# A change to a kernel

A Trainium2 kernel in raw Bass. Each change is traced through the code before it is run; then its result is given, and at the end why.

## The inputs

The reference program's inputs, by name, type and shape:

~~~text
x: float32 [4, 1024, 256]
cond_1024: float32 [4, 256]
ctx_1024: float32 [4, 77, 256]
L0_xcond_w_ada: float32 [256, 2304]
L0_xcond_b_ada: float32 [2304]
L0_xcond_w_qkv: float32 [256, 768]
L0_xcond_b_qkv: float32 [768]
L0_xcond_w_so: float32 [256, 256]
L0_xcond_b_so: float32 [256]
L0_xcond_w_q: float32 [256, 256]
L0_xcond_b_q: float32 [256]
L0_xcond_w_kv: float32 [256, 512]
L0_xcond_b_kv: float32 [512]
L0_xcond_w_co: float32 [256, 256]
L0_xcond_b_co: float32 [256]
L0_xcond_w_m1: float32 [256, 2048]
L0_xcond_b_m1: float32 [2048]
L0_xcond_w_m2: float32 [1024, 256]
L0_xcond_b_m2: float32 [256]
L1_xcond_ln_gamma: float32 [256]
L1_xcond_ln_beta: float32 [256]
L1_xcond_Wq: float32 [256, 256]
L1_xcond_Wk: float32 [256, 256]
L1_xcond_Wv: float32 [256, 256]
L1_xcond_router_W: float32 [768, 3]
L1_xcond_router_b: float32 [3]
L1_xcond_e_w1: float32 [3, 768, 512]
L1_xcond_e_b1: float32 [3, 512]
L1_xcond_e_w2: float32 [3, 512, 256]
L1_xcond_e_b2: float32 [3, 256]
L1_xcond_gate_w1: float32 [768, 256]
L1_xcond_gate_b1: float32 [256]
L1_xcond_gate_w2: float32 [256, 256]
L1_xcond_gate_b2: float32 [256]
L1_xcond_out_w: float32 [256, 256]
L1_xcond_out_b: float32 [256]
~~~

## The kernel

This version passes the check below. Parts that the changes do not touch are left out, as marked.

~~~python
from contextlib import ExitStack
import concourse.bass as bass
from concourse import mybir
F32 = mybir.dt.float32
BF16 = mybir.dt.bfloat16
ALU = mybir.AluOpType
ACT = mybir.ActivationFunctionType
AX = mybir.AxisListType
P = 128
NB, L, C = 4, 1024, 256
CB = C // P
WIN, SHIFT = 128, 64
TILES = 2
UT = TILES * WIN
UNITS = L // UT
H, D = 16, 16
SLOTS, PAIR, PAR = 4, 2, 2
HPS = PAIR * PAR
LC = 77
DV = D + 1
HID = 1024
HJ = HID // P
E = 3
RH = 2 * C
RB = RH // P
W1N = E * RH + C
W1B = W1N // P
EPS0, EPS1 = 1e-6, 1e-5
KNOCKED = -3.0e38
KNOCKED_BELOW = -2.9e38
_slots = ["s0", "p0", "s1", "p1"]
_cross = ["c0", "c1", "y0", "y1"]
BANK_JOBS = [
# ... lines 34 to 41 stand in the diff
]
JOB = {name: (bank, i + (len(jobs) if name == "h10" else 0), len(jobs))
       for bank, jobs in enumerate(BANK_JOBS) for i, name in enumerate(jobs)}
COLS = {}
_n = 0
for _name, _k in (("ada", 9 * CB), ("qkv", 3 * CB), ("q", CB), ("kv", 2 * CB), ("m1", 2 * HJ), ("gamma", CB),
                  ("beta", CB), ("e_b1", E * RB), ("gate_b1", CB), ("cond", NB * CB), ("e_b2", E * CB)):
    COLS[_name] = _n
    _n += _k
NCOL = _n
FIRST_ORDER = ["h00", "h01", "h10", "h11", "h20", "h21", "hg"]
TANH_ORDER = [f"m{j}" for j in range(HJ)] + FIRST_ORDER
TOPK_PER_UNIT = TILES * SLOTS * 4 * HPS
BIAS = ["so", "co", "mo", "e0", "e1", "e2", "g2"]
STEPS_A, STEPS_B = 2, 5
def topk_base(t, s):
    return (t * SLOTS + s) * 4 * HPS
def tb_of(name):
    return 1 - TANH_ORDER.index(name) % 2
def bass_pixart_experts(nc, x, cond, ctx_in, w_ada, b_ada, w_qkv, b_qkv, w_so, b_so, w_q, b_q, w_kv, b_kv,
# ... lines 62 to 66 left out
    with ExitStack() as stack:
# ... lines 68 to 75 left out
        Wkv = sb("Wkv", [P, CB, 2 * C])
# ... lines 77 to 85 left out
        MT = sb("MT", [P, CB, C])
        Wv1 = sb("Wv1", [P, CB, C])
        ident = sb("ident", [P, P])
        cols = sb("cols", [P, NCOL])
# ... lines 90 to 105 left out
        ctx_sb = sb("ctx_sb", [LC, C])
        ctxT = sb("ctxT", [P, CB, LC])
        kc = sb("kc", [P, PAR, CB, LC])
        vc = sb("vc", [LC, H, DV])
        vT1 = sb("vT1", [P, CB, LC])
        GpR = sb("GpR", [P, CB, LC + E])
        Vp = sb("Vp", [LC, W1N + E])
# ... lines 113 to 126 left out
        keys_or_knocked = sb("keys_or_knocked", [P, H * LC])
        km = keys_or_knocked[:, 0:PAR * CB * UT].rearrange("p (e f t) -> p e f t", e=PAR, f=CB)
        K = keys_or_knocked[:, 0:H * LC].rearrange("p (h c) -> p h c", h=H)
        va = sb("va", [P, TILES, H, DV])
        rmax = sb("rmax", [P, TILES, H])
        prob_or_scores = sb("prob_or_scores", [P, TILES * H * LC])
        prob = prob_or_scores[:, 0:H * P].rearrange("p (s i k) -> p s i k", s=SLOTS, i=HPS)
        S = prob_or_scores[:, :].rearrange("p (t h c) -> p t h c", t=TILES, h=H)
        probT = sb("probT", [P, SLOTS, HPS, P])
        rsum = sb("rsum", [P, TILES, H])
# ... lines 137 to 139 left out
        Dx = sb("Dx", [P, TILES, H, LC])
        M1 = sb("M1", [P, TILES, H, 8])
        M2 = sb("M2", [P, H, 8])
# ... lines 143 to 167 left out
        rows = Vp[0:NB, 0:len(BIAS) * C].rearrange("b (n c) -> b n c", n=len(BIAS))
# ... lines 169 to 177 left out
        psum = [stack.enter_context(nc.psum_tensor(f"bank{i}", [P, 512], F32)) for i in range(8)]
# ... lines 179 to 197 left out
        fullA, readA, doneA, gatedA = sem("prepA_full"), sem("prepA_read"), sem("prepA_done"), sem("gatedA")
        fullB, readB, doneB, gatedB = sem("prepB_full"), sem("prepB_read"), sem("prepB_done"), sem("gatedB")
# ... lines 200 to 205 left out
        def wait_drained(eng, name, u):
            bank, i, n = JOB[name]
            eng.wait_ge(drained[bank], u * n + (i + 2))
# ... lines 209 to 211 left out
        def alone(eng):
            eng.sem_inc(passed, 1)
        def bank_of(name):
            return psum[JOB[name][0]]
        HEADS = [(s, j, e) for s in range(SLOTS) for j in range(PAIR) for e in range(PAR)]
# ... lines 217 to 228 left out
        def part_loads(dst, part):
            k = slice(part * CB, (part + 1) * CB)
            return [(dst[:, :, e * RH:(e + 1) * RH], ew1[e][:, k, :]) for e in range(E)] + \
                   [(dst[:, :, E * RH:W1N], gw1[:, k, :])]
# ... lines 233 to 238 left out
        wa_loads = [(Wso[:, :, :], blocks(w_so)), (Wco[:, :, :], blocks(w_co)), (Wqkv[:, :, :], blocks(w_qkv)),
                    (Wkv[:, :, :], blocks(w_kv)), (Wq2[:, :, :], blocks(w_q))]
# ... lines 241 to 243 left out
        wb_loads = [(Wm1[:, :, :], blocks(w_m1)), (Wg2[:, :, :], blocks(gate_w2)), (Wv1[:, :, :], blocks(wv1))] + part_loads(W1nx, 0)
        evidence_loads = part_loads(W1ev, 1)
        e2_rows = e_w2.rearrange("e (k p) n -> p (e k) n", p=P)
        FOLD_JOBS = ["G1", "G2", "G3", "M0", "M1", "r0", "r1", "b01", "b2", "wk", "wq", "MT", "anchor"] + \
# ... lines 248 to 251 left out
        def _(sp):
# ... lines 253 to 268 left out
            def store_y(u):
                r0, r1, r2 = spans(u)
                sp.wait_ge(y_ready, u + 1)
                alone(sp)
# ... lines 273 to 277 left out
            def load_ctx(b):
                sp.dma_start(ctx_sb[:, :], ctx_rows[bass.ds((b & 3) * LC, LC), :]).then_inc(ctx_loaded, 16)
# ... lines 280 to 296 left out
            with sp.Fori(0, NB) as b:
                sp.wait_ge(fullA, b * 3 + 1)
                alone(sp)
                load_ctx(b + 1)
                with sp.Fori(0, UNITS - 1) as r:
                    u = b * UNITS + r
                    wait_drained(sp, "so", u + 1)
                    alone(sp)
# ... lines 305 to 308 left out
                alone(sp)
                load_wm2()
                wait_drained(sp, "so", u + 1)
                alone(sp)
# ... lines 313 to 319 left out
        def _(pe):
            def prep_weights():
                pe.wait_ge(consts, 9)
                pe.wait_ge(cols_loaded, 16 * len(cols_loads))
                pe.transpose(psum[0][:, 0:NCOL], colrows[:, :], ident[0:NCOL, 0:NCOL]).then_inc(init_full, 1)
                pe.wait_ge(silu_ready, 1)
                pe.wait_ge(ada_loaded, 16 * CB)
                for n in range(5):
                    c0, c1 = n * 2 * C, min((n + 1) * 2 * C, 9 * C)
                    for k in range(CB):
                        m = pe.matmul(psum[1 + n][0:NB, 0:c1 - c0], siluT[:, k, :], Wada[k][:, c0:c1], start=(k == 0), stop=(k == CB - 1))
# ... lines 331 to 338 left out
                for n, sec in enumerate((1, 0, 4, 3, 7, 6)):
                    for f in range(CB):
                        m = pe.transpose(psum[7][:, (n * CB + f) * NB:(n * CB + f + 1) * NB], ada[:, sec, f * P:(f + 1) * P], ident[0:NB, 0:NB])
# ... lines 342 to 373 left out
            def fold_expert_biases():
                for name, es in (("b01", (0, 1)), ("b2", (2,))):
                    bk = fold_bank(name)
                    for e in es:
                        for k in range(CB):
                            col = COLS["e_b2"] + e * CB + k
                            m = pe.matmul(bk[0:1, (e % 2) * C:(e % 2 + 1) * C], cols[:, col:col + 1], outw[:, k, :],
                                          start=(k == 0), stop=(k == CB - 1))
                    m.then_inc(fold_full, 1)
            def fold_turn_qk():
                for name, w in (("wk", wk_sb), ("wq", wq_sb)):
                    bk = fold_bank(name)
                    for k in range(CB):
                        for h in range(CB):
                            m = pe.transpose(bk[:, h * C + k * P:h * C + (k + 1) * P], w[:, k, h * P:(h + 1) * P], ident[:, :])
                    m.then_inc(fold_full, 1)
            def fold_qk():
                bk = fold_bank("MT")
# ... lines 392 to 403 left out
                m.then_inc(fold_full, 1)
            def fold_turn_second(e):
                pe.wait_ge(ew2_loaded, 16 if e < 2 else 32)
                src = e * RB if e < 2 else 0
                for h in range(CB):
                    bk = fold_bank(f"t{e}{h}")
                    for k in range(RB):
                        m = pe.transpose(bk[:, k * P:(k + 1) * P], ew2[:, src + k, h * P:(h + 1) * P], ident[:, :])
                    m.then_inc(fold_full, 1)
            def fold_second(e):
                pe.wait_ge(fold_read, FOLD_JOBS.index(f"t{e}1") + 1)
                for k2 in range(RB // 2):
                    bk = fold_bank(f"p{e}{k2}")
                    for k in (2 * k2, 2 * k2 + 1):
                        for h in range(CB):
                            m = pe.matmul(bk[:, (k % 2) * C:(k % 2 + 1) * C], e2T[h][:, k * P:(k + 1) * P], outw[:, h, :],
                                          start=(h == 0), stop=(h == CB - 1))
                    m.then_inc(fold_full, 1)
# ... lines 422 to 456 stand in the diff
                    for h in range(CB):
                        m = pe.matmul(bk[0:LC, c1 - c0:c1 - c0 + E], vT1[:, h, :], Rw[:, CB + h, :],
                                      start=(h == 0), stop=(h == CB - 1))
# ... lines 460 to 469 stand in the diff
                wait_free(pe, name, u)
                bk = bank_of(name)
                for f in range(CB):
                    for k in range(CB):
                        m = pe.matmul(bk[:, f * UT:(f + 1) * UT], w[:, k, c0 + f * P:c0 + (f + 1) * P], src[:, k, :],
                                      start=(k == 0), stop=(k == CB - 1))
                m.then_inc(full[JOB[name][0]], 1)
            def bias_first(name, which):
                i = BIAS.index(which)
                lhsT = ones3 if i >= 3 else chooseB if which == "mo" else chooseA
                pe.matmul(bank_of(name)[:, :], lhsT[:, :], bias3[:, i:i + 1, :].to_broadcast([96, TILES, C]),
                          start=True, stop=False, skip_group_check=True)
            def token_major(name, src, w, nk, last=True):
                bk = bank_of(name)
                for k in range(nk):
                    for t in range(TILES):
                        m = pe.matmul(bk[:, t * C:(t + 1) * C], src[:, k, t * P:(t + 1) * P], w[:, k, :],
                                      start=False, stop=(k == nk - 1), skip_group_check=True)
                m.then_inc(full[JOB[name][0]], 1)
            def a_turn_input(u):
                turn("ln1", xnA, u, normed[0], TILES)
            def a_k(u):
                wait_drained(pe, "ln1", u)
                feature_major("k", Wqkv, C, hA, u)
            def a_q(u):
                feature_major("q", Wqkv, 0, hA, u)
            def a_v(t, u):
                if t == 0:
                    wait_free(pe, "v", u)
                for k in range(CB):
                    m = pe.matmul(bank_of("v")[:, t * C:(t + 1) * C], hA[:, k, t * P:(t + 1) * P], Wqkv[:, k, 2 * C:3 * C],
                                  start=(k == 0), stop=(k == CB - 1))
                if t == TILES - 1:
                    m.then_inc(full[JOB["v"][0]], 1)
            def a_scores(t, s, u):
                if t == 0 and s == 0:
                    wait_drained(pe, "q", u)
                    wait_drained(pe, "k", u)
                wait_free(pe, f"s{t}{s}", u)
                r, w = slice(32 * s, 32 * s + 32), slice(t * P, (t + 1) * P)
                for j in range(PAIR):
                    m = pe.matmul(psum[s][:, j * PAR * P:(j + 1) * PAR * P].rearrange("p (e k) -> p e k", e=PAR), qT[r, j, w], km[r, :, j, w],
                                  start=True, stop=True)
                m.then_inc(full[s], 1)
            def a_turn_probs(t, s, u):
                pe.wait_ge(probs, u * (TILES * SLOTS) + (t * SLOTS + s + 1))
                wait_free(pe, f"p{t}{s}", u)
                for i in range(HPS):
                    m = pe.transpose(psum[s][:, i * P:(i + 1) * P], prob[:, s, i, :], ident[:, :])
                m.then_inc(full[s], 1)
# ... lines 520 to 527 stand in the diff
                    m = pe.matmul(psum[4][:, h * DV:(h + 1) * DV], probT[:, s, i, :], va[:, t, h, :], start=True, stop=True)
                if s == SLOTS - 1:
                    m.then_inc(full[4], 1)
            def a_turn_outputs(name, src, pv, u):
                wait_drained(pe, pv, u)
                wait_free(pe, name, u)
                bk = bank_of(name)
                for f in range(CB):
                    for t in range(TILES):
                        m = pe.transpose(bk[:, f * UT + t * P:f * UT + (t + 1) * P], src[:, t, f * P:(f + 1) * P], ident[:, :])
                m.then_inc(full[JOB[name][0]], 1)
            def a_project(turn_name, src, name, w, u):
                wait_free(pe, name, u)
                bias_first(name, name)
                wait_drained(pe, turn_name, u)
                token_major(name, src, w, CB)
            def a_turn_query(u):
                turn("ln2", xnA, u, normed[1], TILES)
            def a_query(u):
                wait_drained(pe, "ln2", u)
                feature_major("q2", Wq2, 0, hA, u)
            def a_cross_scores(t, s, u):
                if t == 0 and s == 0:
                    wait_drained(pe, "q2", u)
                wait_free(pe, f"c{t}{s}", u)
                r = slice(32 * s, 32 * s + 32)
                for j in range(PAIR):
                    m = pe.matmul(psum[s][:, j * PAR * LC:(j + 1) * PAR * LC].rearrange("p (e k) -> p e k", e=PAR),
                                  q2T[r, j, t * P:(t + 1) * P], kc[r, :, j, :], start=True, stop=True)
                m.then_inc(full[s], 1)
            def a_turn_picked(t, s, u):
# ... lines 559 to 561 left out
                for i in range(HPS):
                    m = pe.transpose(psum[s][0:LC, i * P:(i + 1) * P], Dx[:, t, s * HPS + i, :], ident[:, :])
                m.then_inc(full[s], 1)
            def a_cross_values(t, s, u):
# ... lines 566 to 568 left out
                for i in range(HPS):
                    h = head(s, i)
                    m = pe.matmul(psum[4][:, h * DV:(h + 1) * DV], probT[0:LC, s, i, :], vc[:, h, :], start=True, stop=True)
                if s == SLOTS - 1:
# ... lines 573 to 596 left out
            def b_proto_scores(u):
                wait_drained(pe, "ln4", u)
                wait_free(pe, "ps", u)
                for t in range(TILES):
                    for k in range(CB):
                        m = pe.matmul(psum[7][:, t * (LC + E):(t + 1) * (LC + E)], nxT[:, k, t * P:(t + 1) * P], GpR[:, k, :],
                                      start=(k == 0), stop=(k == CB - 1))
                m.then_inc(full[7], 1)
            def b_turn_weights(u):
                pe.wait_ge(proto_steps, u * 3 + 3)
                wait_free(pe, "wt", u)
                for t in range(TILES):
                    m = pe.transpose(bank_of("wt")[0:LC, t * P:(t + 1) * P], pw[:, t, :], ident[:, :])
                m.then_inc(full[JOB["wt"][0]], 1)
            def b_router(u):
                wait_free(pe, "rt", u)
                for t in range(TILES):
                    m = pe.matmul(psum[7][:, t * E:(t + 1) * E], wT[:, t * P:(t + 1) * P], Vp[:, W1N:W1N + E], start=True, stop=True)
                m.then_inc(full[7], 1)
            def b_first_nx(name, c0, u):
                wait_free(pe, name, u)
                for n in range(2):
                    for k in range(CB):
                        pe.matmul(bank_of(name)[:, n * UT:(n + 1) * UT], W1nx[:, k, c0 + n * P:c0 + (n + 1) * P], nxT[:, k, :],
                                  start=(n == 0 and k == 0), stop=False, skip_group_check=True)
            def b_first_evidence(name, c0, u):
                if name == FIRST_ORDER[0]:
                    wait_drained(pe, "wt", u)
                for n in range(2):
                    m = pe.matmul(bank_of(name)[:, n * UT:(n + 1) * UT], Vp[:, c0 + n * P:c0 + (n + 1) * P], wT[:, :],
                                  start=False, stop=True, skip_group_check=True)
                m.then_inc(full[JOB[name][0]], 1)
            def b_first(name, c0, u):
                b_first_nx(name, c0, u)
                b_first_evidence(name, c0, u)
            def b_second(e, blocks_, u):
                name = f"e{e}"
                for k in blocks_:
                    if k == 0:
                        wait_free(pe, name, u)
                        bias_first(name, name)
                    if k % 2 == 0:
                        pe.wait_ge(gated, u * len(FIRST_ORDER) + (2 * e + k // 2 + 1))
                    for t in range(TILES):
                        m = pe.matmul(psum[7][:, t * C:(t + 1) * C], hE[:, e % 2, k, t * P:(t + 1) * P], W2p[:, e * RB + k, :],
                                      start=False, stop=(k == RB - 1), skip_group_check=True)
                    if k == RB - 1:
                        m.then_inc(full[7], 1)
            def b_gate(u):
                wait_free(pe, "g2", u)
                bias_first("g2", "g2")
                pe.wait_ge(gated, u * len(FIRST_ORDER) + len(FIRST_ORDER))
                token_major("g2", gs, Wg2, CB)
            def first_unit(u):
                pe.wait_ge(init_read, 9)
                a_turn_input(u)
                context_turned(0)
                a_k(u)
                a_q(u)
                context_keys(0)
# ... lines 657 to 662 stand in the diff
                for s in range(SLOTS):
                    a_turn_probs(0, s, u)
                fold_gates(2)
# ... lines 666 to 672 stand in the diff
                for s in range(SLOTS):
                    a_turn_probs(1, s, u)
                fold_mlp_gates(1)
                for s in range(SLOTS):
                    a_values(1, s, u)
                fold_router()
                a_turn_outputs("o1", on, "pv1", u)
                fold_expert_biases()
                pe.wait_ge(prepared, 1)
                pe.wait_ge(gatedA, 4)
                a_project("o1", oT, "so", Wso_g, u)
                fold_turn_qk()
                fold_qk()
                a_turn_query(u)
                a_query(u)
                for t in range(TILES):
                    for s in range(SLOTS):
                        a_cross_scores(t, s, u)
                fold_anchor()
                fold_turn_second(0)
                for s in range(SLOTS):
                    a_turn_picked(0, s, u)
                fold_second(0)
                for s in range(SLOTS):
                    a_cross_values(0, s, u)
                fold_turn_second(1)
                fold_second(1)
                fold_turn_second(2)
                for s in range(SLOTS):
                    a_turn_picked(1, s, u)
                fold_second(2)
                for s in range(SLOTS):
                    a_cross_values(1, s, u)
                a_turn_input(u + 1)
                a_turn_outputs("o2", on2, "xv1", u)
                a_project("o2", oT2, "co", Wco_g, u)
                pe.wait_ge(wb_loaded, 16 * (len(wb_loads) + len(evidence_loads)))
                pe.wait_ge(prepared_b, 1)
            def both(ua, ub, first=None, last=None):
                a_k(ua)
# ... lines 713 to 724 stand in the diff
                    prep_b_evidence(first, 0)
                    prep_b_evidence(first, 1)
                if last is not None:
                    context_keys(last)
                a_v(0, ua)
                if first is not None:
                    prep_b_evidence(first, 2)
                    prep_b_evidence(first, 3)
                if last is not None:
# ... lines 734 to 748 stand in the diff
                a_turn_probs(0, 2, ua)
                a_turn_probs(0, 3, ua)
                a_scores(1, 0, ua)
                b_hidden(2, ub)
                a_scores(1, 1, ua)
                if first is not None:
                    pe.wait_ge(gatedB, first * HJ + HJ)
                b_down(0, ub)
                a_scores(1, 2, ua)
                a_scores(1, 3, ua)
                b_down(1, ub)
                b_hidden(3, ub)
                a_values(0, 0, ua)
                a_values(0, 1, ua)
                b_hidden(4, ub)
                a_values(0, 2, ua)
                a_values(0, 3, ua)
                b_down(2, ub)
# ... lines 767 to 777 left out
                a_turn_outputs("o1", on, "pv1", ua)
# ... lines 779 to 788 left out
                for s in range(SLOTS):
# ... lines 790 to 795 left out
                b_proto_scores(ub)
                b_first_nx("h00", 0, ub)
                b_first_nx("h01", 2 * P, ub)
                b_turn_weights(ub)
                b_first_evidence("h00", 0, ub)
                b_router(ub)
                b_first_evidence("h01", 2 * P, ub)
                b_first("h10", RH, ub)
                b_second(0, (0, 1), ub)
                b_first("h11", RH + 2 * P, ub)
                b_second(0, (2, 3), ub)
                for s in range(SLOTS):
                    a_turn_picked(0, s, ua)
                b_first("h20", 2 * RH, ub)
                a_cross_values(0, 0, ua)
                a_cross_values(0, 1, ua)
                b_second(1, (0, 1), ub)
                a_cross_values(0, 2, ua)
# ... lines 814 to 829 stand in the diff
                a_project("o2", oT2, "co", Wco_g, ua)
            prep_weights()
            first_unit(0)
            with pe.Fori(0, NB) as b:
                both(b * UNITS + 1, b * UNITS, first=b)
                with pe.Fori(1, UNITS - 1) as r:
                    u = b * UNITS + r
                    both(u + 1, u)
                both(b * UNITS + UNITS, b * UNITS + (UNITS - 1), last=b + 1)
        @block.scalar
        def _(act):
            def copy_job(dst, name, u, view=None):
                wait_full(act, name, u)
                act.activation(dst, bank_of(name)[:, :] if view is None else view, ACT.Copy).then_inc(drained[JOB[name][0]], 1)
            def modulate(dst, name, u, scale, shift):
                wait_full(act, name, u)
                for f in range(CB):
                    i = act.activation(dst[:, f, :], bank_of(name)[:, f * UT:(f + 1) * UT], ACT.Identity,
                                       bias=shift(f), scale=scale(f))
                i.then_inc(drained[JOB[name][0]], 1)
            def add_bias(dst, name, u, c0):
                wait_full(act, name, u)
                for f in range(CB):
                    i = act.activation(dst[:, f, :], bank_of(name)[:, f * UT:(f + 1) * UT], ACT.Identity,
                                       bias=cols[:, c0 + f:c0 + f + 1])
# ... lines 855 to 864 left out
            def a_copy_values(u):
                wait_full(act, "v", u)
                act.activation(va[:, :, :, 0:D], bank_of("v")[:, :].rearrange("p (t h d) -> p t h d", t=TILES, h=H), ACT.Copy)\
                   .then_inc(drained[JOB["v"][0]], 1)
            def a_exp(t, s, u):
                wait_drained(act, f"s{t}{s}", u)
                act.activation(prob[:, s], prob[:, s], ACT.Exp, scale=float(D) ** -0.5).then_inc(probs, 1)
            def a_copy_turned(t, s, u, kind, np_=P):
                name = f"{kind}{t}{s}"
                wait_full(act, name, u)
                act.activation(probT[0:np_, s], psum[s][0:np_, :].rearrange("p (i q) -> p i q", i=HPS), ACT.Copy)\
                   .then_inc(drained[s], 1)
# ... lines 877 to 882 left out
            def a_cross_exp(t, half, u):
                act.wait_ge(shifted, u * (TILES * SLOTS) + (2 * (2 * t + half) + 2))
                g = slice(half * (H // 2), (half + 1) * (H // 2))
                act.activation(Dx[:, t, g], Dx[:, t, g], ACT.Exp, scale=float(D) ** -0.5).then_inc(cross_exp, 1)
            def b_tanh_mlp(j, u):
# ... lines 888 to 893 left out
                act.activation(gT[:, j, :], bank_of(name)[:, 0:UT], ACT.Identity, bias=cols[:, c:c + 1]).then_inc(tanh_done, 1)
# ... lines 895 to 911 left out
            def b_affine(u):
                g, c = COLS["gamma"], COLS["beta"]
                modulate(nxT, "ln4", u, lambda f: cols[:, g + f:g + f + 1], lambda f: cols[:, c + f:c + f + 1])
# ... lines 915 to 926 left out
            def stage_a(u):
                a_modulate("ln1", u, 0)
                a_keys(u)
                a_copy_values(u)
                for s in range(SLOTS):
                    a_exp(0, s, u)
                for s in range(SLOTS):
                    a_copy_turned(0, s, u, "p")
                for s in range(SLOTS):
                    a_exp(1, s, u)
                for s in range(SLOTS):
                    a_copy_turned(1, s, u, "p")
                a_copy_outputs("o1", oT, u)
                a_modulate("ln2", u, 2 * CB)
                add_bias(q2T, "q2", u, COLS["q"])
                for t in range(TILES):
                    for s in range(SLOTS):
                        a_copy_scores(t, s, u)
                for t in range(TILES):
                    a_cross_exp(t, 0, u)
                    a_cross_exp(t, 1, u)
                    for s in range(SLOTS):
                        a_copy_turned(t, s, u, "y", LC)
                a_copy_outputs("o2", oT2, u)
            def both(ua, ub, first=None, last=None):
                if last is not None:
# ... lines 953 to 959 stand in the diff
                b_modulate(ub)
                a_exp(0, 1, ua)
                a_copy_turned(0, 0, ua, "p")
# ... lines 963 to 968 stand in the diff
                a_copy_turned(0, 3, ua, "p")
                b_tanh_mlp(2, ub)
                for s in range(SLOTS):
                    a_exp(1, s, ua)
                b_tanh_mlp(3, ub)
                b_tanh_mlp(4, ub)
                a_copy_turned(1, 0, ua, "p")
                a_copy_turned(1, 1, ua, "p")
                b_tanh_mlp(5, ub)
                a_copy_turned(1, 2, ua, "p")
                a_copy_turned(1, 3, ua, "p")
                a_copy_outputs("o1", oT, ua)
                b_tanh_mlp(6, ub)
                b_tanh_mlp(7, ub)
                a_modulate("ln2", ua, 2 * CB)
                add_bias(q2T, "q2", ua, COLS["q"])
                for s in range(SLOTS):
                    a_copy_scores(0, s, ua)
                a_copy_scores(1, 0, ua)
                a_copy_scores(1, 1, ua)
                b_affine(ub)
                a_copy_scores(1, 2, ua)
                a_copy_scores(1, 3, ua)
                b_proto_exp(ub)
                b_copy_weights(ub)
                b_tanh_first("h00", hE[:, 0], 0, 0, ub)
                b_route_exp(ub)
                b_tanh_first("h01", hE[:, 0], 2, 2, ub)
                a_cross_exp(0, 0, ua)
                b_tanh_first("h10", hE[:, 1], 0, 4, ub)
                a_cross_exp(0, 1, ua)
                b_tanh_first("h11", hE[:, 1], 2, 6, ub)
                for s in range(SLOTS):
                    a_copy_turned(0, s, ua, "y", LC)
                b_tanh_first("h20", hE[:, 0], 0, 8, ub)
# ... lines 1004 to 1012 stand in the diff
            act.activation(tanhT[:, :, :], cols[:, COLS["cond"]:COLS["cond"] + NB * CB].rearrange("p (b k) -> p k b", k=CB),
                           ACT.Tanh, scale=0.5).then_inc(init_tanh, 1)
            act.wait_ge(doneA, 1)
            stage_a(0)
            act.wait_ge(prepared_b, 1)
            with act.Fori(0, NB) as b:
                both(b * UNITS + 1, b * UNITS, first=b)
                with act.Fori(1, UNITS - 1) as r:
                    u = b * UNITS + r
                    both(u + 1, u)
                both(b * UNITS + UNITS, b * UNITS + (UNITS - 1), last=b + 1)
        @block.gpsimd
        def _(pool):
            def rstd_of(i, eps, u):
                pool.wait_ge(stats[i], u * 4 + 4)
                alone(pool)
                pool.tensor_scalar(vare[i][:, :], mv[i][:, :, 1], eps, None, ALU.add).then_inc(rstds[i], 1)
# ... lines 1030 to 1046 left out
            def cross(u):
                for t in range(TILES):
                    for s in range(SLOTS):
# ... lines 1050 to 1056 left out
            def both(ua, ub, first=None, last=None):
# ... lines 1058 to 1060 left out
                if last is not None:
                    wait_full(pool, "co", ub)
                    alone(pool)
# ... lines 1064 to 1067 left out
            pool.memset(ident[:, :], 0.0).then_inc(consts, 1)
# ... lines 1069 to 1073 left out
            pool.memset(vc[:, :, :], 1.0).then_inc(consts, 1)
            pool.memset(bias3[:, :, :], 0.0).then_inc(consts, 1)
            pool.wait_ge(consts, 8)
            pool.affine_select(out=ident[:, :], in_=ident[:, :], compare_op=ALU.not_equal, fill=1.0, base=0,
# ... lines 1078 to 1090 left out
        def _(dve):
# ... lines 1092 to 1111 left out
            def prep_weights():
                dve.wait_ge(consts, 9)
                for m, o in ((maskE, 0), (maskO, D)):
                    cv = ident[:, :].rearrange("p (s d) -> p s d", d=32)[:, :, o:o + D]
                    dve.tensor_reduce(m[:, :], cv, AX.XY, ALU.add).then_inc(dve_step, 1)
                step[0] += 2
                chain(dve.tensor_copy(onehot[:, :, :], ident[0:NB, 0:NB].rearrange("p (b a) -> p b a", a=1).to_broadcast([NB, NB, P])))
                chain(dve.tensor_tensor(chosen[:, :], ident[0:96, 0:NB], ident[0:96, 32:32 + NB], ALU.add))
                chain(dve.tensor_tensor(chosen[:, :], chosen[:, :], ident[0:96, 64:64 + NB], ALU.add))
                chain(dve.tensor_copy(choose[:, :, :], chosen[:, :].rearrange("p (b a) -> p b a", a=1).to_broadcast([96, NB, P])))
                read_job(0, lambda: dve.tensor_copy(cols[:, :], psum[0][:, 0:NCOL]))
                dve.wait_ge(init_tanh, 1)
                dve.wait_ge(init_read, 1)
                cond_cols = cols[:, COLS["cond"]:COLS["cond"] + NB * CB].rearrange("p (b k) -> p k b", k=CB)
                chain(dve.scalar_tensor_tensor(siluT[:, :, :], tanhT[:, :, :], 1.0, cond_cols, ALU.add, ALU.mult))
                dve.tensor_scalar(siluT[:, :, :], siluT[:, :, :], 0.5, None, ALU.mult).then_inc(silu_ready, 1)
                for n, col in enumerate((COLS["qkv"] + 2 * CB, COLS["kv"] + CB)):
                    chain(dve.tensor_copy(bv4[:, n], cols[:, col:col + CB].rearrange("p (k a) -> p k a", a=1).to_broadcast([P, CB, NB])))
                chain(dve.tensor_scalar(b1half[:, :], cols[:, COLS["m1"]:COLS["m1"] + HJ], 0.5, None, ALU.mult))
                for e, m in enumerate((maskE, maskO)):
                    chain(dve.tensor_scalar(kbias[:, e, :], cols[:, COLS["qkv"] + CB:COLS["qkv"] + 2 * CB], m[:, 0:1], None, ALU.mult))
# ... lines 1133 to 1165 left out
            def fold_router():
                dve.wait_ge(folded_loaded, 16 * len(folded_loads))
                dve.tensor_copy(GpR[:, :, LC:LC + E], Rw[:, 0:CB, :])
# ... lines 1169 to 1181 left out
            def fold_qk():
                read_fold("MT", lambda bk: dve.tensor_copy(MT[:, :, :].rearrange("p h c -> p (h c)"), bk[:, :]))
            def fold_anchor():
                def read(bk):
                    v = bk[:, 0:W1B * NB].rearrange("p (n b) -> p b n", b=NB)
                    b1 = cols[:, COLS["e_b1"]:COLS["e_b1"] + W1B]
                    for b in range(NB):
                        i = dve.tensor_tensor(betas[:, b, :], v[:, b, :], b1, ALU.add)
                    return i
                read_fold("anchor", read)
            def fold_turn_second(e):
                for h in range(CB):
                    read_fold(f"t{e}{h}", lambda bk: dve.tensor_copy(e2T[h], bk[:, :]))
            def fold_second(e):
                for k2 in range(RB // 2):
                    k = e * RB + 2 * k2
                    read_fold(f"p{e}{k2}", lambda bk: dve.tensor_scalar(W2p[:, k:k + 2, :].rearrange("p k c -> p (k c)"), bk[:, :], 0.25, None, ALU.mult))
            def prepared_for_b():
                dve.wait_ge(wb_loaded, 16 * (len(wb_loads) + len(evidence_loads)))
                dve.tensor_scalar(Wg2[:, :, :], Wg2[:, :, :], 0.5, None, ALU.mult).then_inc(prepared_b, 1)
            def prep_a(b):
                bb = b & 3
                dve.tensor_copy(modA[:, :], mods[:, bass.ds(bb, 1), 0:8].rearrange("p a n -> p (a n)")).then_inc(stepA, 1)
                dve.tensor_copy(chooseA[:, :], choose[:, bass.ds(bb, 1), :].rearrange("p a n -> p (a n)")).then_inc(doneA, 1)
# ... lines 1206 to 1225 stand in the diff
                dve.tensor_copy(rbias[:, :], rbias_all[:, bass.ds(b, 1), :].rearrange("p a n -> p (a n)")).then_inc(stepB, 1)
                dve.tensor_copy(betaF[:, :], betas[:, bass.ds(b, 1), :].rearrange("p a n -> p (a n)")).then_inc(stepB, 1)
                dve.wait_ge(stepB, b * 4 + 4)
                alone(dve)
                dve.tensor_scalar(betaH[:, :], betaF[:, :], 0.5, None, ALU.mult).then_inc(doneB, 1)
# ... lines 1231 to 1243 stand in the diff
                dve.wait_ge(stats[i], u * 4 + 2)
                alone(dve)
                for t in range(TILES):
                    dve.bn_aggr(mv[i][:, t, :], stat[i][:, t, :]).then_inc(stats[i], 1)
            def ln_apply(i, src, dst, u):
                dve.wait_ge(rstds[i], u * 2 + 2)
                dve.wait_ge(stats[i], u * 4 + 4)
                for t in range(TILES):
                    dve.tensor_scalar(dst[:, t, :], src[:, t, :], mv[i][:, t, 0:1], rstd[i][:, t:t + 1], ALU.subtract, ALU.mult)\
                       .then_inc(normed[i], 1)
            def a_bias_queries(u):
                wait_full(dve, "q", u)
                for f in range(CB):
                    c = COLS["qkv"] + f
                    i = dve.tensor_scalar(qT[:, f, :], bank_of("q")[:, f * UT:(f + 1) * UT], cols[:, c:c + 1], None, ALU.add)
                i.then_inc(drained[JOB["q"][0]], 1)
            def slot_scores(s):
                return psum[s][:, :].rearrange("p (i k) -> p i k", i=HPS)
# ... lines 1262 to 1264 left out
            def a_subtract(t, s, u):
                dve.wait_ge(row_max, u * (TILES * SLOTS) + (t * SLOTS + s + 1))
# ... lines 1267 to 1274 left out
            def a_normalise(n, name, dst, t, u):
                wait_full(dve, name, u)
                v = psum[4][:, 0:H * DV].rearrange("p (h d) -> p h d", h=H)
                dve.reciprocal(rsum[:, t, :], v[:, :, D]).then_inc(sums_inverted, 1)
                dve.wait_ge(sums_inverted, u * 4 + n + 1)
                dve.tensor_tensor(dst[:, t, :].rearrange("p (h d) -> p h d", h=H), v[:, :, 0:D],
                                  rsum[:, t, :].rearrange("p (h a) -> p h a", a=1).to_broadcast([P, H, D]), ALU.mult)\
# ... lines 1282 to 1286 left out
            def a_topk(t, s, u, steps=(0, 1, 2, 3)):
# ... lines 1288 to 1290 left out
                if 0 in steps:
                    alone(dve)
                def phase(n, one):
                    if n not in steps:
                        return
                    for i in range(HPS):
                        if n and i % 2 == 0:
                            dve.wait_ge(topk, base + ((n - 1) * HPS + i + 2))
                            alone(dve)
# ... lines 1300 to 1304 left out
            def a_pick(t, half, u):
                dve.wait_ge(cross_exp, u * (TILES * 2) + (2 * t + half + 1))
                dve.wait_ge(topk, u * TOPK_PER_UNIT + topk_base(t, 2 * half + 1) + 4 * HPS)
                g = slice(half * (H // 2), (half + 1) * (H // 2))
                dve.scalar_tensor_tensor(Dx[:, t, g].rearrange("p h c -> p (h c)"), K[:, g, :].rearrange("p h c -> p (h c)"), KNOCKED_BELOW,
                                         Dx[:, t, g].rearrange("p h c -> p (h c)"), ALU.is_lt, ALU.mult).then_inc(picked, 1)
            def b_swiglu(j, u):
# ... lines 1312 to 1317 left out
                dve.scalar_tensor_tensor(gT[:, j, :], bank_of(name)[:, UT:2 * UT], cols[:, c:c + 1], gT[:, j, :], ALU.add, ALU.mult)\
# ... lines 1319 to 1385 left out
            def first_unit(u):
# ... lines 1387 to 1392 left out
                a_softmax(0, range(SLOTS), u)
                fold_gates(1)
                fold_gates(2)
                a_softmax(1, range(SLOTS), u)
                fold_gates(3)
                a_normalise(0, "pv0", on, 0, u)
# ... lines 1399 to 1401 left out
                a_normalise(1, "pv1", on, 1, u)
                wait_drained(dve, "pv1", u)
# ... lines 1404 to 1414 left out
                for s in range(SLOTS):
# ... lines 1416 to 1430 left out
                a_normalise(2, "xv0", on2, 0, u)
# ... lines 1432 to 1435 left out
                a_normalise(3, "xv1", on2, 1, u)
# ... lines 1437 to 1439 left out
            def both(ua, ub, first=None, last=None):
                if last is not None:
                    wait_drained(dve, "ln2", ub)
                    alone(dve)
# ... lines 1444 to 1462 left out
                a_softmax(0, range(SLOTS), ua)
# ... lines 1464 to 1470 left out
                a_normalise(0, "pv0", on, 0, ua)
                b_swiglu(5, ub)
                a_normalise(1, "pv1", on, 1, ua)
# ... lines 1474 to 1500 left out
                b_silu("h10", hE[:, 1], 0, ub)
# ... lines 1502 to 1511 left out
                a_normalise(2, "xv0", on2, 0, ua)
                b_mix(1, ub)
                b_silu("h21", hE[:, 0], 2, ub)
                b_silu("hg", gs, 0, ub)
                b_mix(2, ub)
                a_normalise(3, "xv1", on2, 1, ua)
# ... lines 1518 to 1521 left out
                alone(dve)
# ... lines 1523 to 1551 left out
~~~

## The check

Each version is built for the chip and then run in the instruction-level simulator with its race detector on. The run must end, and the outputs must be finite and agree with the reference within bounds. A version can fail by a data race, a semaphore race, a deadlock, NaN or inf, wrong values, a read of memory that it has not written, or a refusal by the build. The simulator fills memory that was never written with NaN and refuses most reads of bytes that still belong to an earlier tile. The race detector takes semaphore waits and drains, with what follows from them, as order. Queue order serves between TensorE's matmuls and transposes, except in the row-tile case below; on another engine it does not order a compute instruction's write after an earlier compute instruction's read, whatever the distance. It also counts as data races, when nothing orders them, two engines on one PSUM bank and 32-partition quadrant, reads included; two matmuls from different row tiles of one tiling mode into one bank and quadrant; and two Pool instructions in which different Q7 cores both read or both write the same 16 partitions, the cores being counted from each operand's start partition. A wait on an engine's compute instruction covers its earlier compute instructions. Most reads of SBUF or PSUM bytes last written under another tensor's name are refused, padding included.

## Change 1, to the kernel above

~~~diff
--- before.py
+++ after.py
@@ -34,8 +34,8 @@
     ["q"] + [f"{x}{0}" for x in _slots] + ["o1"] + [f"{x}{0}" for x in _cross] + ["o2"],
     [f"{x}{1}" for x in _slots] + ["so"] + [f"{x}{1}" for x in _cross] + ["co"],
     ["k"] + [f"{x}{2}" for x in _slots] + ["ln2"] + [f"{x}{2}" for x in _cross],
-    ["ln1", "v"] + [f"{x}{3}" for x in _slots] + ["q2"] + [f"{x}{3}" for x in _cross],
-    ["pv0", "pv1", "h10", "xv0", "xv1"],
+    ["ln1"] + [f"{x}{3}" for x in _slots] + ["q2"] + [f"{x}{3}" for x in _cross],
+    ["v", "pv0", "pv1", "h10", "xv0", "xv1"],
     ["ln3", "m1", "m3", "m5", "m7", "h01", "h11", "h21"],
     ["m0", "m2", "m4", "m6", "ln4", "h00", "h20", "hg"],
     ["mo", "ps", "wt", "rt", "e0", "e1", "e2", "g2"],
@@ -422,35 +422,35 @@
             def context_turned(b):
                 pe.wait_ge(ctx_loaded, b * 16 + 16)
                 for k in range(CB):
-                    m = pe.transpose(psum[4][:, k * LC:(k + 1) * LC], ctx_sb[:, k * P:(k + 1) * P], ident[0:LC, 0:LC])
+                    m = pe.transpose(psum[3][:, k * LC:(k + 1) * LC], ctx_sb[:, k * P:(k + 1) * P], ident[0:LC, 0:LC])
                 m.then_inc(fullA, 1)
             def context_keys(b):
                 pe.wait_ge(readA, b * 3 + 1)
                 for f in range(CB):
                     for k in range(CB):
-                        m = pe.matmul(psum[4][:, f * LC:(f + 1) * LC], Wkv[:, k, f * P:(f + 1) * P], ctxT[:, k, :],
+                        m = pe.matmul(psum[3][:, f * LC:(f + 1) * LC], Wkv[:, k, f * P:(f + 1) * P], ctxT[:, k, :],
                                       start=(k == 0), stop=(k == CB - 1))
                 m.then_inc(fullA, 1)
             def context_values(b):
                 pe.wait_ge(readA, b * 3 + 2)
                 for k in range(CB):
-                    m = pe.matmul(psum[4][0:LC, 0:C], ctxT[:, k, :], Wkv[:, k, C:2 * C], start=(k == 0), stop=(k == CB - 1))
+                    m = pe.matmul(psum[3][0:LC, 0:C], ctxT[:, k, :], Wkv[:, k, C:2 * C], start=(k == 0), stop=(k == CB - 1))
                 m.then_inc(fullA, 1)
             def prep_b_context(b):
                 for h in range(CB):
                     for k in range(CB):
-                        m = pe.matmul(psum[4][:, h * LC:(h + 1) * LC], Wv1[:, k, h * P:(h + 1) * P], ctxT[:, k, :],
+                        m = pe.matmul(psum[3][:, h * LC:(h + 1) * LC], Wv1[:, k, h * P:(h + 1) * P], ctxT[:, k, :],
                                       start=(k == 0), stop=(k == CB - 1))
                 for c in range(CB):
                     for k in range(CB):
-                        m = pe.matmul(psum[4][:, C + c * LC:C + (c + 1) * LC], MT[:, k, c * P:(c + 1) * P], ctxT[:, k, :],
+                        m = pe.matmul(psum[3][:, C + c * LC:C + (c + 1) * LC], MT[:, k, c * P:(c + 1) * P], ctxT[:, k, :],
                                       start=(k == 0), stop=(k == CB - 1))
                 m.then_inc(fullB, 1)
             def prep_b_evidence(b, n):
                 if n == 0:
                     pe.wait_ge(readB, b * 5 + 1)
                 c0, c1 = n * 512, min((n + 1) * 512, W1N)
-                bk = psum[7 - n]
+                bk = psum[(7, 6, 5, 3)[n]]
                 for h in range(CB):
                     m = pe.matmul(bk[0:LC, 0:c1 - c0], vT1[:, h, :], W1ev[:, h, c0:c1], start=(h == 0), stop=(h == CB - 1))
                 if n == 3:
@@ -460,10 +460,10 @@
                 m.then_inc(fullB, 1)
             def turn(name, src, u, sem_, per):
                 wait_free(pe, name, u)
-                pe.wait_ge(sem_, u * per + per)
                 bk = bank_of(name)
-                for f in range(CB):
-                    for t in range(TILES):
+                for t in range(TILES):
+                    pe.wait_ge(sem_, u * per + (t + 1))
+                    for f in range(CB):
                         m = pe.transpose(bk[:, f * UT + t * P:f * UT + (t + 1) * P], src[:, t, f * P:(f + 1) * P], ident[:, :])
                 m.then_inc(full[JOB[name][0]], 1)
             def feature_major(name, w, c0, src, u):
@@ -520,8 +520,6 @@
             def a_values(t, s, u):
                 if s == 0:
                     wait_free(pe, f"pv{t}", u)
-                    if t == 0:
-                        wait_drained(pe, "v", u)
                 wait_drained(pe, f"p{t}{s}", u)
                 for i in range(HPS):
                     h = head(s, i)
@@ -657,6 +655,7 @@
                 a_v(0, u)
                 a_v(1, u)
                 context_values(0)
+                pe.wait_ge(readA, 3)
                 for s in range(SLOTS):
                     a_scores(0, s, u)
                 fold_gates(1)
@@ -666,7 +665,6 @@
                 for s in range(SLOTS):
                     a_scores(1, s, u)
                 fold_gates(3)
-                pe.wait_ge(readA, 3)
                 for s in range(SLOTS):
                     a_values(0, s, u)
                 fold_mlp_gates(0)
@@ -713,12 +711,9 @@
                 if first is not None:
                     for name in ("hg", "h21", "g2"):
                         wait_drained(pe, name, ub - 1)
-                    wait_drained(pe, "xv1", ub)
                     alone(pe)
                     prep_b_context(first)
                 if last is not None:
-                    wait_drained(pe, "xv1", ub)
-                    alone(pe)
                     context_turned(last)
                 a_q(ua)
                 if first is not None:
@@ -734,15 +729,15 @@
                     context_values(last)
                 a_scores(0, 0, ua)
                 a_scores(0, 1, ua)
-                a_v(1, ua)
                 a_scores(0, 2, ua)
-                a_scores(0, 3, ua)
                 if first is not None:
                     pe.wait_ge(readB, first * 5 + 5)
                 if last is not None:
                     pe.wait_ge(readA, last * 3 + 3)
+                a_scores(0, 3, ua)
                 turn("ln3", xnB, ub, normed[2], TILES)
                 a_turn_probs(0, 0, ua)
+                a_v(1, ua)
                 b_hidden(0, ub)
                 a_turn_probs(0, 1, ua)
                 b_hidden(1, ub)
@@ -814,16 +809,15 @@
                 a_cross_values(0, 3, ua)
                 b_second(1, (2, 3), ub)
                 b_first("h21", 2 * RH + 2 * P, ub)
-                b_first("hg", 3 * RH, ub)
                 for s in range(SLOTS):
                     a_turn_picked(1, s, ua)
                 b_second(2, (0, 1), ub)
                 a_cross_values(1, 0, ua)
                 a_cross_values(1, 1, ua)
-                b_second(2, (2,), ub)
+                b_first("hg", 3 * RH, ub)
                 a_cross_values(1, 2, ua)
                 a_cross_values(1, 3, ua)
-                b_second(2, (3,), ub)
+                b_second(2, (2, 3), ub)
                 a_turn_input(ua + 1)
                 a_turn_outputs("o2", on2, "xv1", ua)
                 b_gate(ub)
@@ -953,7 +947,6 @@
                     act.wait_ge(doneA, last + 1)
                 a_modulate("ln1", ua, 0)
                 a_keys(ua)
-                a_copy_values(ua)
                 a_exp(0, 0, ua)
                 if first is not None:
                     act.wait_ge(doneB, first + 1)
@@ -963,6 +956,7 @@
                 a_exp(0, 2, ua)
                 b_tanh_mlp(0, ub)
                 a_exp(0, 3, ua)
+                a_copy_values(ua)
                 a_copy_turned(0, 1, ua, "p")
                 b_tanh_mlp(1, ub)
                 a_copy_turned(0, 2, ua, "p")
@@ -1004,9 +998,9 @@
                 a_cross_exp(1, 0, ua)
                 b_tanh_first("h21", hE[:, 0], 2, 10, ub)
                 a_cross_exp(1, 1, ua)
+                for s in range(SLOTS):
+                    a_copy_turned(1, s, ua, "y", LC)
                 b_tanh_first("hg", gs, 0, 12, ub)
-                for s in range(SLOTS):
-                    a_copy_turned(1, s, ua, "y", LC)
                 a_copy_outputs("o2", oT2, ua)
                 b_gate_tanh(ub)
             act.wait_ge(init_read, 1)
@@ -1206,20 +1200,20 @@
             def context_turned(b):
                 dve.wait_ge(fullA, b * 3 + 1)
                 alone(dve)
-                dve.tensor_copy(ctxT[:, :, :].rearrange("p k c -> p (k c)"), psum[4][:, 0:CB * LC]).then_inc(readA, 1)
+                dve.tensor_copy(ctxT[:, :, :].rearrange("p k c -> p (k c)"), psum[3][:, 0:CB * LC]).then_inc(readA, 1)
             def context_keys(b):
                 dve.wait_ge(fullA, b * 3 + 2)
                 alone(dve)
                 for f in range(CB):
                     for e, m in enumerate((maskE, maskO)):
                         c = COLS["kv"] + f
-                        i = dve.tensor_scalar(kc[:, e, f, :], psum[4][:, f * LC:(f + 1) * LC], cols[:, c:c + 1], m[:, 0:1],
+                        i = dve.tensor_scalar(kc[:, e, f, :], psum[3][:, f * LC:(f + 1) * LC], cols[:, c:c + 1], m[:, 0:1],
                                               ALU.add, ALU.mult)
                 i.then_inc(readA, 1)
             def context_values(b):
                 dve.wait_ge(fullA, b * 3 + 3)
                 alone(dve)
-                dve.tensor_copy(vc[:, :, 0:D], psum[4][0:LC, 0:C].rearrange("p (h d) -> p h d", h=H)).then_inc(readA, 1)
+                dve.tensor_copy(vc[:, :, 0:D], psum[3][0:LC, 0:C].rearrange("p (h d) -> p h d", h=H)).then_inc(readA, 1)
             def prep_b(b):
                 dve.tensor_copy(modB[:, :], mods[:, bass.ds(b, 1), 8:12].rearrange("p a n -> p (a n)")).then_inc(stepB, 1)
                 dve.tensor_copy(chooseB[:, :], choose[:, bass.ds(b, 1), :].rearrange("p a n -> p (a n)")).then_inc(stepB, 1)
@@ -1231,13 +1225,13 @@
             def prep_b_context(b):
                 dve.wait_ge(fullB, b * 5 + 1)
                 alone(dve)
-                dve.tensor_copy(vT1[:, :, :].rearrange("p k c -> p (k c)"), psum[4][:, 0:CB * LC])
-                dve.tensor_copy(GpR[:, :, 0:LC], psum[4][:, C:C + CB * LC].rearrange("p (k c) -> p k c", k=CB)).then_inc(readB, 1)
+                dve.tensor_copy(vT1[:, :, :].rearrange("p k c -> p (k c)"), psum[3][:, 0:CB * LC])
+                dve.tensor_copy(GpR[:, :, 0:LC], psum[3][:, C:C + CB * LC].rearrange("p (k c) -> p k c", k=CB)).then_inc(readB, 1)
             def prep_b_evidence(b, k):
                 dve.wait_ge(fullB, b * 5 + 2 + k)
                 alone(dve)
                 c0, c1 = k * 512, min((k + 1) * 512, W1N + E)
-                dve.tensor_copy(Vp[:, c0:c1], psum[7 - k][0:LC, 0:c1 - c0]).then_inc(readB, 1)
+                dve.tensor_copy(Vp[:, c0:c1], psum[(7, 6, 5, 3)[k]][0:LC, 0:c1 - c0]).then_inc(readB, 1)
             def ln_stats(i, src, u):
                 for t in range(TILES):
                     dve.bn_stats(stat[i][:, t, :], src[:, t, :]).then_inc(stats[i], 1)
~~~

### Trace

1. Hunks in order.
- BANK_JOBS: "v" moves from bank 3 to the head of bank 4. Bank 3 has 9 jobs and bank 4 has 6.
- Context and evidence on TensorE: `psum[4]` becomes `psum[3]`, and evidence banks become (7, 6, 5, 3).
- `turn`: waits per tile, loop order t then f.
- `a_values`: loses the wait on "v".
- `first_unit`: `pe.wait_ge(readA, 3)` moves ahead of the first scores.
- `both` on PE: two waits on "xv1" and one `alone` go; `a_v(1)` and `a_scores(0, 3)` move later.
- Late part of `both` on PE: "hg" and `b_second(2, ...)` move.
- ACT: `a_copy_values` moves after `a_exp(0, 3)`; the "y1" copies move before the "hg" tanh.
- DVE: context and evidence reads follow to bank 3.

2. Job numbering. Bank 4 is now v 0, pv0 1, pv1 2, h10 3+6=9, xv0 4, xv1 5, with n=6. For u=0, h10 is 0·6+9 = 9, which equals 1·6+3, the place between pv1 and xv0 of unit 1. At u=7 it is 51 = 8·6+3. `wait_drained` asks for u·n+i+2 and follows the table. The slot that h10 leaves empty in unit 0 is filled in lines left out. Nothing printed contradicts the new count.

3. Bank 3 order in `both`: ln1, s03, p03, s13, p13, q2, c03, c13, y03, y13. The turn of ln1 for `ua + 1` comes after `a_turn_picked(1, s, ua)`, so y13 precedes it. The job order agrees with issue order.

4. `turn`. `ln_apply` increments `normed[i]` once per tile, so tile 0 of unit u is done at u·2+1 and tile 1 at u·2+2. For u=0 the waits are 1 and 2; for u=7, 15 and 16. The increments come from one engine in tile order. Each transpose reads only `src[:, t, ...]`, which is the tile waited for. The columns `f * UT + t * P` are the same set as before. This holds for the printed calls, whose `per` is TILES.

5. "v" in bank 4. Does `a_v(0)` overwrite xv1 of the earlier unit? `wait_free(pe, "v", u)` in `a_v` covers the preceding job in that bank, which is xv1 of u-1. Does `a_values(0, 0)` read `va` before ACT has written it? `wait_free(pe, "pv0", u)` now waits for the job ahead of pv0, and that job is v, drained by `a_copy_values`. The removed wait is therefore replaced by the table. The write of `va` follows `wait_full(act, "v", u)`, incremented by the last matmul of `a_v(1)`, behind all earlier `a_values` reads on TensorE; matmuls complete in program order by the Trainium skill's TensorE page.

6. Could the moved `a_copy_values` make a cycle? ACT reaches it after `a_exp(0, 3)` and `b_tanh_mlp(0)`. The latter needs `b_hidden(0)`, which PE issues after `a_turn_probs(0, 0)` and `a_v(1)`. `a_turn_probs(0, 0)` needs only `a_exp(0, 0)`, first on ACT among these. PE reaches `a_scores(0, 3)` before all of them. No cycle is visible.

7. Late moves. `a_cross_values(1, 0)` needs the y10 copy; ACT now does the y1 copies straight after `a_cross_exp(1, 1)` and before "hg". PE issues all `a_turn_picked(1, s)` before "hg" too. The order is consistent on both engines. `b_gate` still follows all of `b_second(2, ...)`.

8. Context in `both`, bank 3. With `first`, `a_k(ua)` runs `wait_drained(pe, "ln1", u)` before `prep_b_context(first)` writes `psum[3]`. Evidence 3 writes bank 3 behind `readB >= b*5+1` from n == 0, so the DVE read of the context columns is over. `a_scores(0, 3)` sits after `readB >= first*5+5`. For b=0 those are 1 and 5; for b=3, 16 and 20. With `last`, `context_turned(last)` again follows `a_k(ua)`; keys and values wait for `readA` at 3·last+1 and +2, and `a_scores(0, 3)` for +3. The dropped waits on "xv1" also kept kc and vc; those DVE writes wait for `fullA`, incremented by TensorE behind its earlier reads. These uses are ordered.

9. Context in `first_unit`. The unchanged head reads `a_turn_input(u)`, `context_turned(0)`, `a_k(u)`, `a_q(u)`, `context_keys(0)`. Here the context transpose stands before `a_k`, not after it. Is ln1 of unit 0 out of bank 3 by then?
- `a_turn_input(0)` writes `psum[3]` columns 0 to 511 (f·256 + t·128) and increments `full[3]`.
- `context_turned(0)` waits only for `pe.wait_ge(ctx_loaded, b * 16 + 16)`, that is 16, from the load of `ctx_sb`. It then transposes into `psum[3][:, 0:154]`.
- The reader of ln1 is ACT: `act.wait_ge(doneA, 1)`, then `stage_a(0)`, `a_modulate("ln1", 0, 0)`, which takes the bank and increments `drained[3]`.
- PE first waits for that increment in `a_k(u)`: `wait_drained(pe, "ln1", u)`, issued after the context transposes.

Nothing printed orders the ACT read before these TensorE writes. In the earlier code they went to `psum[4]`, so no wait was needed.

10. Could `ctx_loaded` carry the order? It counts the DMA into `ctx_sb`. The SP lines that issue the first load are left out; the printed `load_ctx` has no wait of its own and the loop's one waits on `fullA`. Nothing shown ties it to the drain of ln1. `init_read >= 9` comes before both writes and does not separate them.

11. Consequence. TensorE may overwrite columns 0 to 153 (tile 0 of f=0 and 26 columns of tile 1) while or before ACT reads them. The DVE `context_turned` read of `psum[3][:, 0:CB * LC]` waits only on `fullA >= 1`, so it can also meet the ACT read in the same bank. The Trainium skill's PSUM page says any two of these engines on one bank and quadrant at once collide, reads included. hA would also take context values, giving wrong numbers if the run went on. The moved `readA >= 3` guards only s03 and comes too late.

12. Weighing. The steady loops close; the fault lies in the prologue, where the bank moved but `context_turned(0)` kept its place before the ln1 drain wait. The pair TensorE write against ACT read in bank 3 is unordered on every schedule, so the race detector should be the first to object. Wrong values would follow behind it. The forecast is a data race on PSUM bank 3 in unit 0.

Verdict before the run: it fails with a data race (chance of passing: 4 in 100).

### Result

The version failed with a data race.

~~~text
PsumBankConflict: PSUM bank conflict (core 0): Activation READ(bank3) and the earlier PE WRITE(bank3) both use PSUM bank 3, partitions 0-31, and nothing orders them: the earlier instruction is PE instruction #35 and engine Activation is only synchronized with PE instructions through #33.
Prior Instruction I-372 :  PE Matmult out=[dt.float32@bank3_set+77:[[512, 128], [1, 77]]] in=[dt.float32@ident_set:[[128, 77], [1, 77]], dt.float32@ctx_sb_set+128:[[256, 77], [1, 128]]] start_tensor_calc=True stop_tensor_calc=True is_transpose=True tile_size=(128, 128) tile_position=(0, 0)  update:S[prepA_full]++1
Current Instruction I-2830 : ACT Activation wait:S[full3]>=1 out=[dt.float32@hA_set:[[512, 128], [1, 256]]] in=[dt.float32@bank3_set:[[512, 128], [1, 256]], dt.float32@modA_set+2:[[8, 128], [1, 1]], dt.float32@modA_set:[[8, 128], [1, 1]], 0] func=ActivationFunctionType.Identity 
~~~

## Trying a fix

Step 9 found it. PE #35 is `context_turned(0)`'s second transpose, columns 77 to 153 of bank 3. ACT's ln1 read waits only for `full3>=1`, hence PE #33. The transposes must follow ln1's drain; placing them behind `a_k(u)` reuses its wait, as `both` does.

~~~diff
--- before.py
+++ after.py
@@ -649,6 +649,6 @@
                 pe.wait_ge(init_read, 9)
                 a_turn_input(u)
+                a_k(u)
                 context_turned(0)
-                a_k(u)
                 a_q(u)
                 context_keys(0)
~~~

`a_k(0)` waits for ln1's drain, so the context transposes follow the ACT read, and the DVE read behind `fullA` follows too. No count changes. The new risk is a deadlock if the left-out DVE prologue waits for `fullA` before giving `doneA`; the normalising must already precede that wait, so this is unlikely. Fold banks left out, or a later conflict that this one hid, weigh more. Chance of passing: 82 in 100.

The patched version passed the check.

The run confirms the order of `first_unit` in the simulator; the patched version was not run on a chip. The patch cures the fault and keeps every line of the change. It gives up the overlap of the first context transposes with ACT's read of ln1, and puts the K matmuls ahead of them. The forecast guessed at the left-out DVE prologue and fold banks; no deadlock or bank conflict appeared. No run tested the hunks alone.

## Why change 1 failed

One PSUM bank and 32-partition quadrant may not be used by two engines without an order between them, reads included. The rule comes from the check and from the Trainium skill's PSUM page, by which an overlap on a chip gives `PSUM_COLLISION` and wrong data. Even without overlap in time, a context write landing before the read replaces turned input. Before the change these lines were safe because the context used `psum[4]`.

The trace in hindsight. The forecast was right. Step 9 decided it and step 10 ruled out `ctx_loaded` as an order. Step 11's "columns 0 to 153" recounts: 2·77 = 154 columns, and 154 − 128 = 26 gives its 26 columns of tile 1. Step 1 is false in "Bank 3 has 9 jobs": without "v" it has ten, the ones that step 3 lists; no later step rests on that count. Steps 2 and 10 leaned on left-out lines. The first run settles the first-unit doubt; step 8's steady loops are settled for the simulator by the patched version.

To carry over. When scratch work moves to another PSUM bank, check in the prologue as well as the loops that the bank's previous reader is ordered before the first write, by a direct wait or through a chain of waits, since a wait that stands one call later on the same queue does not protect that write.
